# A change to a kernel

A Trainium2 kernel in Tile. Each change is traced through the code before it is run; then its result is given, and at the end why.

## The inputs

From the reference program:

~~~python
kernel_name = 'mk_gps_d1_gnn_r8_cf39e1'
~~~

The reference program's inputs, by name, type and shape:

~~~text
x: float32 [12500, 256]
src: int32 [200000]
dst: int32 [200000]
edge_weight: float32 [200000]
L0_gnn_W: float32 [256, 256]
L0_gnn_b: float32 [256]
L0_mix_Wqkv: float32 [1536, 256]
L0_mix_Wout: float32 [256, 512]
L0_mix_bout: float32 [256]
L0_ffn_gate_w: float32 [256, 8]
L0_ffn_gate_b: float32 [8]
L0_ffn_w1: float32 [8, 256, 1024]
L0_ffn_b1: float32 [8, 1024]
L0_ffn_w2: float32 [8, 1024, 256]
L0_ffn_b2: float32 [8, 256]
~~~

## The kernel

This version passes the check below. Parts that the changes do not touch are left out, as marked.

~~~python
from contextlib import ExitStack
import concourse.bass as bass
import concourse.tile as tile
from concourse import mybir
from concourse.bass import ds
from concourse._compat import with_exitstack
F32 = mybir.dt.float32
BF = mybir.dt.bfloat16
I32 = mybir.dt.int32
AF = mybir.ActivationFunctionType
OP = mybir.AluOpType
AX = mybir.AxisListType
PSUM = bass.MemoryType.PSUM
DRAM = bass.MemoryType.DRAM
Off = bass.IndirectOffsetOnAxis
N, D, NE = 12500, 256, 200000
# ... lines 17 to 23 stand in the diff
NS = NB + NB % 2
EB = 125
EC = NE // EB
# ... lines 27 to 37 stand in the diff
FMAX = 3.4028234663852886e38
MAGIC = 12582912.0
@with_exitstack
def gps_layer(ctx: ExitStack, tc: tile.TileContext, x, src, dst, ew, gW, gb, Wqkv, Wout, bout,
              gate_w, gate_b, w1, b1, w2, b2, out):
    nc = tc.nc
    V, S, G, T, SY = nc.vector, nc.scalar, nc.gpsimd, nc.tensor, nc.sync
    ctx.enter_context(tc.manual_schedule())
    cst = ctx.enter_context(tc.tile_pool(name="cst", bufs=1))
    dram = ctx.enter_context(tc.tile_pool(name="dram", bufs=1, space=DRAM))
# ... lines 48 to 54 stand in the diff
    dif = cst.tile([128, 128], I32, name="dif")
    G.iota(dif, pattern=[[1, 128]], base=0, channel_multiplier=-1)
    ident = cst.tile([128, 128], F32, name="ident")
    V.tensor_scalar(ident, dif, 0.0, None, op0=OP.is_equal)
    identb = cst.tile([128, 128], BF, name="identb")
    V.tensor_copy(identb, ident)
    lows = cst.tile([128, 128], BF, name="lows")
    V.tensor_scalar(lows, dif, 0.0, None, op0=OP.is_gt)
    lowi = cst.tile([128, 128], BF, name="lowi")
    V.tensor_scalar(lowi, dif, 0.0, None, op0=OP.is_ge)
    onesb = cst.tile([128, 128], BF, name="onesb")
    V.memset(onesb, 1.0)
    iof = cst.tile([128, 128], F32, name="iof")
    G.iota(iof, pattern=[[1, 128]], base=0, channel_multiplier=0, allow_small_or_imprecise_dtypes=True)
    iob = cst.tile([128, 128], BF, name="iob")
    V.tensor_copy(iob, iof)
    ut_i = cst.tile([128, CT, CT + 1], I32, name="ut_i")
    G.iota(ut_i, pattern=[[-1, CT], [1, CT + 1]], base=0, channel_multiplier=0)
    U = cst.tile([128, CT, CT + 1], BF, name="U")
    V.tensor_scalar(U, ut_i, 0.0, None, op0=OP.is_gt)
    bias = cst.tile([128, D], F32, name="bias")
    bias2 = cst.tile([128, D], F32, name="bias2")
    SY.dma_start(bias, bcast(gb, 128, D))
    SY.dma_start(bias2, bcast(bout, 128, D))
    V.tensor_add(bias, bias, bias2)
    epsc = cst.tile([128, 1], F32, name="epsc")
    V.memset(epsc, EPS)
    Mw = cst.tile([128, 2, D], F32, name="Mw")
    zr = cst.tile([128, 4096], F32, name="zr")
    G.memset(zr, 0.0)
    def zero_lists():
        flat = L_d.rearrange("a b -> (a b)")
        tot = LRR * 2
        per = tot // 128
        v = flat.rearrange("(p q) -> p q", p=128)
        for q in range(0, per, 4096):
            SY.dma_start(v[:, q:min(per, q + 4096)], zr[:, :min(per, q + 4096) - q])
    wp = ctx.enter_context(tc.tile_pool(name="wp", bufs=1))
    WgT = wp.tile([128, 2, D], F32, name="WgT")
    WkvT = wp.tile([128, 2, 2 * H * DH], F32, name="WkvT")
    WoT = wp.tile([128, 4, D], F32, name="WoT")
    Wq = wp.tile([128, 4, D], F32, name="Wq")
    with tc.tile_pool(name="pw", bufs=2) as pw, tc.tile_pool(name="pwp", bufs=2, space=PSUM) as pwp:
        wg = pw.tile([128, 2, D], F32, name="wg")
        SY.dma_start(wg, gW.rearrange("(a p) c -> p a c", p=128))
        SY.dma_start(Wq, Wqkv[0:512].rearrange("(a p) c -> p a c", p=128))
        wo = pw.tile([128, 2, 512], F32, name="wo")
        SY.dma_start(wo, Wout.rearrange("(a p) c -> p a c", p=128))
        cent = pw.tile([128, 128], F32, name="cent")
        V.tensor_copy(cent, ident)
        for h in range(2):
            hs = slice(h * 64, h * 64 + 64)
            V.tensor_scalar(cent[hs, hs], cent[hs, hs], -1.0 / DH, None, op0=OP.add)
        wkv = pw.tile([128, 8, D], F32, name="wkv")
        SY.dma_start(wkv, Wqkv[512:1536].rearrange("(a p) c -> p a c", p=128))
        for a in range(2):
            p = pwp.tile([128, 2, 128], F32, name="p")
            for c in range(2):
                T.transpose(p[:, c, :], wg[:, a, c * 128:(c + 1) * 128], ident)
            S.activation(WgT[:, :, a * 128:(a + 1) * 128], p, AF.Copy)
        for a in range(4):
            p = pwp.tile([128, 2, 128], F32, name="p")
            for c in range(2):
                T.transpose(p[:, c, :], wo[:, c, a * 128:(a + 1) * 128], ident)
            S.activation(WoT[:, a, :], p.rearrange("p a b -> p (a b)"), AF.Copy)
        for a in range(8):
            p = pwp.tile([128, 2, 128], F32, name="p")
            for c in range(2):
                T.matmul(p[:, c, :], wkv[:, a, c * 128:(c + 1) * 128], cent, start=True, stop=True)
            S.activation(WkvT[:, :, a * 128:(a + 1) * 128], p, AF.Copy)
    ecst = ctx.enter_context(ExitStack())
    ep = ecst.enter_context(tc.tile_pool(name="ep", bufs=1))
    key = ep.tile([EB, EC], F32, name="key")
    sbh = ep.tile([EB, EC], BF, name="sbh")
    wv = ep.tile([EB, EC], F32, name="wv")
    SY.dma_start(wv, ew.rearrange("(p c) -> p c", p=EB))
    with tc.tile_pool(name="ep0", bufs=1) as ep0:
        si = ep0.tile([EB, EC], I32, name="si")
        di = ep0.tile([EB, EC], I32, name="di")
        SY.dma_start(si, src.rearrange("(p c) -> p c", p=EB))
        SY.dma_start(di, dst.rearrange("(p c) -> p c", p=EB))
        sf = ep0.tile([EB, EC], F32, name="sf")
        sb = ep0.tile([EB, EC], F32, name="sb")
        V.tensor_copy(sf, si)
        V.tensor_scalar(sb, sf, 1.0 / B, -(B - 1) / (2 * B), op0=OP.mult, op1=OP.add)
        V.tensor_scalar(sb, sb, MAGIC, None, op0=OP.add)
        V.tensor_scalar(sb, sb, MAGIC, None, op0=OP.subtract)
        V.tensor_copy(sbh, sb)
        V.scalar_tensor_tensor(sf, sb, -float(B), sf, op0=OP.mult, op1=OP.add)
# ... lines 144 to 158 stand in the diff
        def sort_one(c):
            cs = slice(c * CT, (c + 1) * CT)
            O[c] = so.tile([EB, CT, NS], BF, name="O", bufs=4)
            V.tensor_tensor(O[c], iob[:EB, None, :NS].to_broadcast([EB, CT, NS]),
                            sbh[:, cs, None].to_broadcast([EB, CT, NS]), op=OP.is_equal)
        def sort_hot(c):
            pf = sps.tile([NS, CT + 1], F32, name="pf", bufs=2)
            for t in range(CT):
                T.matmul(pf, O[c][:, t, :], U[:EB, t, :], start=(t == 0), stop=(t == CT - 1))
            Of[c] = so.tile([EB, CT, NS], F32, name="Of", bufs=5)
            S.activation(Of[c], O[c], AF.Copy)
# ... lines 170 to 176 stand in the diff
            V.tensor_tensor(cnt[:, 1:2], cnt[:, 1:2], pf[:, CT:CT + 1], op=OP.max)
        def sort_count(c):
            cb[c] = so.tile([EB, CT, NS], BF, name="cb")
            for g in range(4):
                pc = sps.tile([EB, 4, NS], F32, name="pc", bufs=2)
                T.matmul(pc, lows[:EB, :EB], O[c][:, 4 * g:4 * g + 4, :], start=True, stop=False)
                for t in range(4):
                    T.matmul(pc[:, t, :], cc[c][:, 4 * g + t:4 * g + t + 1].to_broadcast([NS, EB]),
                             identb[:NS, :NS], start=False, stop=(t == 3))
                S.activation(cb[c][:, 4 * g:4 * g + 4, :], pc, AF.Copy)
        def sort_rank(c):
            cs = slice(c * CT, (c + 1) * CT)
            V.tensor_tensor(cb[c], cb[c], O.pop(c), op=OP.mult)
            f5 = so.tile([EB, CT, NS // 2], BF, name="f5")
            V.tensor_tensor(f5, cb[c][:, :, :NS // 2], cb[c][:, :, NS // 2:], op=OP.add)
            rk = so.tile([EB, CT], BF, name="rk")
            with nc.allow_low_precision("one term of the sum is not zero"):
                V.tensor_reduce(rk, f5, axis=AX.X, op=OP.add)
            R = so.tile([EB, CT, RC], BF, name="R")
            V.tensor_tensor(R, iob[:EB, None, :RC].to_broadcast([EB, CT, RC]),
                            rk[:, :, None].to_broadcast([EB, CT, RC]), op=OP.is_equal)
            Rm[c] = so.tile([EB, CT, RC, 2], F32, name="Rm", bufs=3)
            G.tensor_tensor(Rm[c][:, :, :, 0], R, key[:, cs, None].to_broadcast([EB, CT, RC]), op=OP.mult)
            G.tensor_tensor(Rm[c][:, :, :, 1], R, wv[:, cs, None].to_broadcast([EB, CT, RC]), op=OP.mult)
        def sort_place(c):
            pm = sps.tile([NS, RC, 2], F32, name="pm")
            for t in range(CT):
                T.matmul(pm, Of[c][:, t, :], Rm[c][:, t], start=(t == 0), stop=(t == CT - 1))
            ms = so.tile([NS, RC, 2], F32, name="ms", bufs=3)
# ... lines 206 to 212 stand in the diff
            for i in range(NCH + 5):
                if 0 <= i - 5 < NCH:
                    sort_store(i - 5, ms.pop(i - 5))
                if i < NCH:
                    sort_one(i)
                if 0 <= i - 1 < NCH:
                    sort_sum(i - 1, pf.pop(i - 1))
                    sort_count(i - 1)
                yield
                if 0 <= i - 4 < NCH:
                    ms[i - 4] = sort_place(i - 4)
                if i < NCH:
                    pf[i] = sort_hot(i)
# ... lines 226 to 278 stand in the diff
        V.tensor_scalar(ov[:, 1:2], cnt[:, 1:2], float(RC), None, op0=OP.is_gt)
        po = sps.tile([2, NS], F32, name="pf", bufs=2)
        T.matmul(po, ov, ident[:NS, :NS], start=True, stop=True)
        o1 = so.tile([2, 1], F32, name="o1")
        V.tensor_reduce(o1, po, axis=AX.X, op=OP.max)
        po2 = sps.tile([1, 2], F32, name="pm")
        T.matmul(po2, o1, ident[:2, :2], start=True, stop=True)
        o2 = so.tile([1, 1], F32, name="o2")
        V.tensor_reduce(o2, po2, axis=AX.X, op=OP.max)
        bad = cst.tile([1, 1], I32, name="bad")
        V.tensor_copy(bad, o2)
    ecst.close()
    badv = nc.values_load(bad[0:1, 0:1], min_val=0, max_val=1)
    with tc.If(badv > 0):
        with tc.tile_pool(name="fb", bufs=1) as fb, tc.tile_pool(name="fbp", bufs=1, space=PSUM) as fbp:
            zero_lists()
            with tc.For_i(0, EC) as i:
                s_i = fb.tile([EB, 1], I32, name="s_i")
                d_i = fb.tile([EB, 1], I32, name="d_i")
                w_i = fb.tile([EB, 1], F32, name="w_i")
                for t, a in ((s_i, src), (d_i, dst), (w_i, ew)):
                    SY.dma_start(t, a.rearrange("(c p) -> c p", p=EB)[ds(i, 1), :].rearrange("c p -> p c"))
                m = fb.tile([EB, D], F32, name="m")
                G.indirect_dma_start(out=m, out_offset=None, in_=z_d[:, :], in_offset=Off(ap=d_i[:, :1], axis=0))
                V.tensor_scalar(m, m, w_i, None, op0=OP.mult)
                s_f = fb.tile([EB, 1], F32, name="s_f")
                V.tensor_copy(s_f, s_i)
                pe = fbp.tile([EB, EB], F32, name="pe")
                T.matmul(pe, s_f.to_broadcast([EB, EB]), ident[:EB, :EB], start=True, stop=True)
                eq = fb.tile([EB, EB], F32, name="eq")
                V.tensor_scalar(eq, pe, s_f, None, op0=OP.is_equal)
                pq = fbp.tile([EB, D], F32, name="pq")
                T.matmul(pq, eq, m, start=True, stop=True)
                low = fb.tile([EB, EB], F32, name="low")
                V.tensor_scalar(low, dif[:EB, :EB], 0.0, None, op0=OP.is_lt)
                V.tensor_tensor(low, low, eq, op=OP.mult)
                du = fb.tile([EB, 1], F32, name="du")
                V.tensor_reduce(du, low, axis=AX.X, op=OP.add)
                V.tensor_scalar(du, du, BIG, None, op0=OP.mult)
                w_x = fb.tile([EB, 1], I32, name="w_x")
                V.tensor_tensor(w_x, du, s_f, op=OP.add)
                cur = fb.tile([EB, D], F32, name="cur")
                G.indirect_dma_start(out=cur, out_offset=None, in_=xr_d[:, :], in_offset=Off(ap=s_i[:, :1], axis=0))
                V.tensor_add(cur, cur, pq)
                G.indirect_dma_start(out=xr_d[:, :], out_offset=Off(ap=w_x[:, :1], axis=0), in_=cur, in_offset=None,
                                     bounds_check=N - 1, oob_is_err=False)
    rcst = ctx.enter_context(ExitStack())
    gp = rcst.enter_context(tc.tile_pool(name="gp", bufs=2))
    ap_ = rcst.enter_context(tc.tile_pool(name="ap_", bufs=2))
    rp = rcst.enter_context(tc.tile_pool(name="rp", bufs=2))
    ps = rcst.enter_context(tc.tile_pool(name="ps", bufs=1, space=PSUM))
    gwt = rp.tile([128, 2, E], F32, name="gwt", bufs=1)
    SY.dma_start(gwt, gate_w.rearrange("(a p) e -> p a e", p=128))
    gbt = rp.tile([128, E], F32, name="gbt", bufs=1)
    SY.dma_start(gbt, bcast(gate_b, 128, E))
    rev = rp.tile([128, E], F32, name="rev", bufs=1)
    V.tensor_scalar(rev, iof[:, :E], -1.0, float(E), op0=OP.mult, op1=OP.add)
    lim = rp.tile([128, E], F32, name="lim", bufs=1)
    V.tensor_scalar(lim, iof[:, :E], float(CAP), float(CAP), op0=OP.mult, op1=OP.add)
    base = rp.tile([128, E], F32, name="base", bufs=1)
    V.tensor_scalar(base, iof[:, :E], float(CAP), -1.0, op0=OP.mult, op1=OP.add)
    tok = rp.tile([128, 1], F32, name="tok", bufs=1)
    G.iota(tok, pattern=[[1, 1]], base=1, channel_multiplier=1, allow_small_or_imprecise_dtypes=True)
# ... lines 342 to 530 stand in the diff
        b1r = xw.tile([E * F // 128, 128], F32, name="b1r", bufs=1)
        SY.dma_start(b1r, b1.rearrange("e (f p) -> (e f) p", p=128))
        pb = xps.tile([128, 512], F32, name="pb", bufs=1)
        T.transpose(pb[:, :64], b1r, ident[:64, :64])
        b1t = xw.tile([128, E, F // 128], F32, name="b1t", bufs=1)
        S.activation(b1t.rearrange("p a b -> p (a b)"), pb[:, :64], AF.Copy)
        b2t = xw.tile([128, E * D], F32, name="b2t", bufs=1)
        SY.dma_start(b2t, bcast(b2, 128, E * D))
        for e in range(E):
            w1t = xw.tile([128, 2, F], F32, name="w1t")
            SY.dma_start(w1t, w1[e].rearrange("(a p) f -> p a f", p=128))
            w2t = xw.tile([128, 8, D], F32, name="w2t")
            SY.dma_start(w2t, w2[e].rearrange("(a p) d -> p a d", p=128))
            for s0 in range(0, CAP, 512):
                ns = min(512, CAP - s0)
                nt = (ns + 127) // 128
                rt = xp.tile([128, 4, RW], F32, name="rt")
                full = ns // 128
                r0 = e * CAP + s0
                if full:
                    SY.dma_start(rt[:, :full], rb_d[r0:r0 + full * 128].rearrange("(a p) c -> p a c", p=128))
                if ns % 128:
                    SY.dma_start(rt[:ns % 128, full], rb_d[r0 + full * 128:r0 + ns])
                xt = xp.tile([128, 2, 512], F32, name="ext")
                for i in range(nt):
                    n = min(128, ns - i * 128)
                    pt = xps.tile([128, 2, 128], F32, name="ept")
                    for c in range(2):
                        T.transpose(pt[:, c, :n], rt[:n, i, c * 128:(c + 1) * 128], ident[:n, :n])
                    S.activation(xt[:, :, i * 128:i * 128 + n], pt[:, :, :n], AF.Copy)
                hT = xp.tile([128, 8, 512], F32, name="hT")
                for f in range(8):
                    ph = xps.tile([128, 512], F32, name="ph")
                    for c in range(2):
                        T.matmul(ph[:, :ns], w1t[:, c, f * 128:(f + 1) * 128], xt[:, c, :ns],
                                 start=(c == 0), stop=(c == 1))
                    S.activation(hT[:, f, :ns], ph[:, :ns], AF.Relu, bias=b1t[:, e, f:f + 1])
                for i in range(nt):
                    n = min(128, ns - i * 128)
                    py = xps.tile([128, D], F32, name="epy")
                    for f in range(8):
                        T.matmul(py[:n], hT[:, f, i * 128:i * 128 + n], w2t[:, f, :], start=(f == 0), stop=(f == 7))
                    y = xp.tile([128, D], F32, name="y")
                    V.tensor_tensor(y[:n], py[:n], b2t[:n, e * D:(e + 1) * D], op=OP.add)
                    V.tensor_scalar(y[:n], y[:n], rt[:n, i, 2 * D:2 * D + 1], None, op0=OP.mult)
                    u = xp.tile([128, D], F32, name="u")
                    V.tensor_scalar(u[:n], y[:n], FMAX, 1.0e4, op0=OP.is_gt, op1=OP.mult)
                    v2 = xp.tile([128, D], F32, name="v2")
                    V.tensor_scalar(v2[:n], y[:n], -FMAX, -1.0e4, op0=OP.is_lt, op1=OP.mult)
                    V.tensor_tensor(u[:n], u[:n], v2[:n], op=OP.add)
                    fin = xp.tile([128, D], I32, name="fin")
                    V.tensor_scalar(fin[:n], y[:n], 0.0, 0.0, op0=OP.mult, op1=OP.is_equal)
                    V.copy_predicated(u[:n], fin[:n], y[:n])
                    V.tensor_tensor(u[:n], u[:n], rt[:n, i, D:2 * D], op=OP.add)
                    ti = xp.tile([128, 1], F32, name="ti")
                    V.tensor_scalar(ti[:n], rt[:n, i, 2 * D + 1:2 * D + 2], 0.0, BIG, op0=OP.is_equal, op1=OP.mult)
                    tj = xp.tile([128, 1], I32, name="tj")
                    V.scalar_tensor_tensor(tj[:n], rt[:n, i, 2 * D + 1:2 * D + 2], -1.0, ti[:n], op0=OP.add,
                                           op1=OP.add)
                    G.indirect_dma_start(out=out, out_offset=Off(ap=tj[:n, :1], axis=0), in_=u[:n], in_offset=None,
                                         bounds_check=N - 1, oob_is_err=False)
_INS = ["x", "src", "dst", "edge_weight", "L0_gnn_W", "L0_gnn_b", "L0_mix_Wqkv", "L0_mix_Wout", "L0_mix_bout",
        "L0_ffn_gate_w", "L0_ffn_gate_b", "L0_ffn_w1", "L0_ffn_b1", "L0_ffn_w2", "L0_ffn_b2"]
def kernel(**inputs):
# ... lines 595 to 599 left out
    for name in _INS:
        a = np.ascontiguousarray(inputs[name])
        arrays[f"in_{name}_dram"] = a
        args.append(nc.dram_tensor(f"in_{name}_dram", a.shape, mybir.dt.from_np(a.dtype), kind="ExternalInput").ap())
    args.append(nc.dram_tensor("out_0_dram", (N, D), F32, kind="ExternalOutput").ap())
# ... lines 605 to 608 left out
~~~

## The check

Each version is built for the chip and then run in the instruction-level simulator with its race detector on. The run must end, and the outputs must be finite and agree with the reference within bounds. A version can fail by a data race, a semaphore race, a deadlock, NaN or inf, wrong values, a read of memory that it has not written, or a refusal by the build. The simulator fills memory that was never written with NaN and refuses most reads of bytes that still belong to an earlier tile. Tile gives a tile its slot at its first write; tiles of one tag take their slots in the order in which the code first writes them, while other ready work may be reordered; a deadlock over slots is found when the kernel is built.

## Change 1, to the kernel above

~~~diff
--- before.py
+++ after.py
@@ -17,7 +17,7 @@
 H, DH = 8, 64
 E, F, CAP = 8, 1024, 1954
 EPS = 1e-5
-B = 122
+B = 116
 NB = -(-N // B)
 NL = N - (NB - 1) * B
 NP = NB * B
@@ -27,11 +27,11 @@
 CT = 16
 NCH = EC // CT
 RC = 48
-TB = 17
+TB = 16
 LCAP = TB * 128
 LROW = LCAP + RC
-LRR = -(-NS * LROW // 64) * 64
-GB = 10
+LRR = -(-NS * LROW // (64 * RC)) * 64 * RC
+GB = 12
 RW = 2 * D + 2
 RBR = -(-E * CAP // 128) * 128
 BIG = 1.0e6
@@ -48,7 +48,7 @@
     z_d = dram.tile([NP, D], F32, name="z_d")
     xr_d = dram.tile([NP, D], F32, name="xr_d")
     xt_d = dram.tile([NB, 128, 2 * B], F32, name="xt_d")
-    L_d = dram.tile([LRR, 2], F32, name="L_d")
+    L_d = dram.tile([LRR // RC, 2 * RC], F32, name="L_d")
     rb_d = dram.tile([RBR, RW], F32, name="rb_d")
     def bcast(ap, p, n, off=0):
         return bass.AP(tensor=ap.tensor, offset=ap.offset + off, ap=[[0, p], [1, n]])
@@ -144,15 +144,17 @@
         V.tensor_copy(key, di)
         V.scalar_tensor_tensor(key, key, 128.0, sf, op0=OP.mult, op1=OP.add)
     zero_lists()
-    rbz = rb_d.rearrange("a b -> (a b)").rearrange("(p q) -> p q", p=128)
-    perz = RBR * RW // 128
-    for q in range(0, perz, 4096):
-        n = min(perz, q + 4096) - q
-        SY.dma_start(rbz[:, q:q + n], zr[:, :n])
+    def zero_rows():
+        v = rb_d.rearrange("a b -> (a b)").rearrange("(p q) -> p q", p=128)
+        per = RBR * RW // 128
+        for q in range(0, per, 4096):
+            n = min(per, q + 4096) - q
+            SY.dma_start(v[:, q:q + n], zr[:, :n])
+            yield
     cnt = cst.tile([NS, 2], F32, name="cnt")
     V.memset(cnt, 0.0)
     lbase = cst.tile([NS, 1], F32, name="lbase")
-    G.iota(lbase, pattern=[[1, 1]], base=0, channel_multiplier=LROW, allow_small_or_imprecise_dtypes=True)
+    G.iota(lbase, pattern=[[1, 1]], base=0, channel_multiplier=2 * LROW, allow_small_or_imprecise_dtypes=True)
     with tc.tile_pool(name="so", bufs=2) as so, tc.tile_pool(name="zp", bufs=2) as zp, \
             tc.tile_pool(name="sps", bufs=1, space=PSUM) as sps:
         O, Of, cc, oi, cb, Rm = {}, {}, {}, {}, {}, {}
@@ -170,7 +172,9 @@
             cc[c] = so.tile([NS, CT], BF, name="cc")
             S.activation(cc[c], pf[:, :CT], AF.Copy)
             oi[c] = so.tile([NS, 1], I32, name="oi", bufs=6)
-            V.scalar_tensor_tensor(oi[c], cnt[:, 0:1], float(LCAP), lbase, op0=OP.min, op1=OP.add)
+            of = so.tile([NS, 1], F32, name="of")
+            V.tensor_scalar(of, cnt[:, 0:1], float(LCAP), 2.0, op0=OP.min, op1=OP.mult)
+            V.tensor_add(oi[c], of, lbase)
             return pf
         def sort_sum(c, pf):
             V.tensor_add(cnt[:, 0:1], cnt[:, 0:1], pf[:, CT:CT + 1])
@@ -206,7 +210,7 @@
             S.activation(ms, pm, AF.Copy)
             return ms
         def sort_store(c, ms):
-            G.indirect_dma_start(out=L_d[:, :], out_offset=Off(ap=oi.pop(c)[:, :1], axis=0),
+            G.indirect_dma_start(out=L_d[:, :], out_offset=Off(ap=oi.pop(c)[:, :1], axis=1),
                                  in_=ms.rearrange("p a b -> p (a b)"), in_offset=None)
         def sort_gen():
             pf, ms = {}, {}
@@ -226,53 +230,78 @@
                 if 0 <= i - 2 < NCH:
                     sort_rank(i - 2)
                 yield
+        def z_load(g, xg):
+            nb = min(4, NB - g)
+            xg[g] = zp.tile([B, 4, D], F32, name="xg", bufs=3)
+            if g + nb < NB:
+                SY.dma_start(xg[g][:, :nb], x[g * B:(g + nb) * B].rearrange("(b p) d -> p b d", p=B))
+                return
+            V.memset(xg[g][:, nb - 1], 0.0)
+            if nb > 1:
+                SY.dma_start(xg[g][:, :nb - 1], x[g * B:(NB - 1) * B].rearrange("(b p) d -> p b d", p=B))
+            SY.dma_start(xg[g][:NL, nb - 1], x[(NB - 1) * B:])
         def z_gen():
-            for g in range(0, NB, 4):
+            xg, mv, rs, xn, zs, pt = {}, {}, {}, {}, {}, {}
+            z_load(0, xg)
+            z_load(4, xg)
+            def stats(g):
                 nb = min(4, NB - g)
-                rows = slice(g * B, (g + nb) * B)
-                xg = zp.tile([B, 4, D], F32, name="xg")
-                if g + nb < NB:
-                    SY.dma_start(xg[:, :nb], x[rows].rearrange("(b p) d -> p b d", p=B))
-                else:
-                    V.memset(xg[:, nb - 1], 0.0)
-                    SY.dma_start(xg[:, :nb - 1], x[g * B:(NB - 1) * B].rearrange("(b p) d -> p b d", p=B))
-                    SY.dma_start(xg[:NL, nb - 1], x[(NB - 1) * B:])
+                if g + 8 < NB:
+                    z_load(g + 8, xg)
                 st = zp.tile([B, 4, 6], F32, name="st")
-                mv = zp.tile([B, 4, 2], F32, name="mv")
+                mv[g] = zp.tile([B, 4, 2], F32, name="mv")
                 for b in range(nb):
-                    V.bn_stats(st[:, b], xg[:, b])
+                    V.bn_stats(st[:, b], xg[g][:, b])
                 for b in range(nb):
-                    V.bn_aggr(mv[:, b], st[:, b])
-                rs = zp.tile([B, 4], F32, name="rs")
-                S.activation(rs[:, :nb], mv[:, :nb, 1], AF.Sqrt, bias=epsc[:B])
-                V.reciprocal(rs[:, :nb], rs[:, :nb])
-                xn = zp.tile([B, 4, D], F32, name="xn")
+                    V.bn_aggr(mv[g][:, b], st[:, b])
+                rs[g] = zp.tile([B, 4], F32, name="rs")
+                S.activation(rs[g][:, :nb], mv[g][:, :nb, 1], AF.Sqrt, bias=epsc[:B])
+            def norm(g):
+                nb = min(4, NB - g)
+                V.reciprocal(rs[g][:, :nb], rs[g][:, :nb])
+                xn[g] = zp.tile([B, 4, D], F32, name="xn")
                 for b in range(nb):
-                    V.tensor_scalar(xn[:, b], xg[:, b], mv[:, b, 0:1], rs[:, b:b + 1],
+                    V.tensor_scalar(xn[g][:, b], xg[g][:, b], mv[g][:, b, 0:1], rs[g][:, b:b + 1],
                                     op0=OP.subtract, op1=OP.mult)
                 xr = zp.tile([B, 4, D], F32, name="xr")
-                G.tensor_tensor(xr[:, :nb], xg[:, :nb], bias[:B, None, :].to_broadcast([B, nb, D]), op=OP.add)
-                SY.dma_start(xr_d[rows].rearrange("(b p) d -> p b d", p=B), xr[:, :nb])
+                G.tensor_tensor(xr[:, :nb], xg.pop(g)[:, :nb], bias[:B, None, :].to_broadcast([B, nb, D]), op=OP.add)
+                SY.dma_start(xr_d[g * B:(g + nb) * B].rearrange("(b p) d -> p b d", p=B), xr[:, :nb])
+                zs[g] = zp.tile([B, 4, D], F32, name="zs")
+            def turn(b):
+                p = sps.tile([128, 2, B], F32, name="pt", bufs=1)
+                for c in range(2):
+                    T.transpose(p[:, c, :], xn[b // 4 * 4][:, b % 4, c * 128:(c + 1) * 128], ident[:B, :B])
+                pt[b] = zp.tile([128, 2, B], F32, name="xt", bufs=3)
+                S.activation(pt[b], p, AF.Copy)
+                SY.dma_start(xt_d[b], pt[b].rearrange("p a b -> p (a b)"))
+            def mul(b):
+                g = b // 4 * 4
+                pz = sps.tile([B, D], F32, name="pz", bufs=1)
+                for c in range(2):
+                    T.matmul(pz, pt[b][:, c, :], WgT[:, c, :], start=(c == 0), stop=(c == 1))
+                S.activation(zs[g][:, b % 4], pz, AF.Copy)
+                if b == NB - 1 or b % 4 == 3:
+                    nb = min(4, NB - g)
+                    SY.dma_start(z_d[g * B:(g + nb) * B].rearrange("(b p) d -> p b d", p=B), zs[g][:, :nb])
+            for i in range(NB + 7):
+                if i % 4 == 0 and i < NB:
+                    stats(i)
+                if i % 4 == 2 and 0 <= i - 2 < NB:
+                    norm(i - 2)
+                if 0 <= i - 6 < NB:
+                    mul(i - 6)
+                if 0 <= i - 5 < NB:
+                    turn(i - 5)
                 yield
-                zs = zp.tile([B, 4, D], F32, name="zs")
-                for b in range(nb):
-                    pt = sps.tile([128, 2, B], F32, name="pt", bufs=1)
-                    for c in range(2):
-                        T.transpose(pt[:, c, :], xn[:, b, c * 128:(c + 1) * 128], ident[:B, :B])
-                    xt = zp.tile([128, 2, B], F32, name="xt", bufs=3)
-                    S.activation(xt, pt, AF.Copy)
-                    SY.dma_start(xt_d[g + b], xt.rearrange("p a b -> p (a b)"))
-                    pz = sps.tile([B, D], F32, name="pz", bufs=2)
-                    for c in range(2):
-                        T.matmul(pz, xt[:, c, :], WgT[:, c, :], start=(c == 0), stop=(c == 1))
-                    S.activation(zs[:, b], pz, AF.Copy)
-                    if b % 2:
-                        yield
-                SY.dma_start(z_d[rows].rearrange("(b p) d -> p b d", p=B), zs[:, :nb])
-        zg = z_gen()
-        for _ in sort_gen():
-            next(zg, None)
+        zg, zrg = z_gen(), zero_rows()
+        for i, _ in enumerate(sort_gen()):
+            if i >= 4:
+                next(zg, None)
+            if i > 40 and i % 4 == 0:
+                next(zrg, None)
         for _ in zg:
+            pass
+        for _ in zrg:
             pass
         ov = so.tile([NS, 2], F32, name="ov")
         V.tensor_scalar(ov[:, 0:1], cnt[:, 0:1], float(LCAP), None, op0=OP.is_gt)
@@ -342,189 +371,295 @@
     there = rp.tile([128, 1], F32, name="there", bufs=1)
     V.tensor_scalar(there, tok, float(NL), None, op0=OP.is_le)
     eb = {}
-    NEB = 56
-    def gather_gen():
-        for q in range(-(-NB // GB)):
-            ng = min(GB, NB - q * GB)
-            mt = gp.tile([128, GB, TB, 2], F32, name="mt")
-            lv = bass.AP(tensor=L_d.tensor, offset=L_d[q * GB * LROW:, :].offset,
-                         ap=[[2 * TB, 128], [2 * LROW, ng], [1, 2 * TB]])
-            SY.dma_start(mt[:, :ng].rearrange("p a b c -> p a (b c)"), lv)
-            ki = gp.tile([128, GB, TB], I32, name="ki")
-            V.tensor_copy(ki[:, :ng], mt[:, :ng, :, 0])
-            dsti = gp.tile([128, GB, TB], I32, name="dsti")
-            V.tensor_scalar(dsti[:, :ng], ki[:, :ng], 7, None, op0=OP.logical_shift_right)
-            V.tensor_scalar(ki[:, :ng], ki[:, :ng], 127, None, op0=OP.bitwise_and)
-            sl = gp.tile([128, GB, TB], F32, name="sl")
-            V.tensor_copy(sl[:, :ng], ki[:, :ng])
-            for j in range(ng):
-                b = q * GB + j
-                xb = gp.tile([B, D], F32, name="xb", bufs=3)
-                SY.dma_start(xb, xr_d[b * B:(b + 1) * B])
-                acc = ps.tile([B, D], F32, name="acc", bufs=2)
-                for t in range(TB):
-                    g = gp.tile([128, D], F32, name="g", bufs=10)
-                    G.indirect_dma_start(out=g, out_offset=None, in_=z_d[:, :],
-                                         in_offset=Off(ap=dsti[:, j, t:t + 1], axis=0))
-                    s1 = gp.tile([128, B], F32, name="s1", bufs=4)
-                    V.tensor_scalar(s1, iof[:, :B], sl[:, j, t:t + 1], mt[:, j, t, 1:2],
-                                    op0=OP.is_equal, op1=OP.mult)
-                    T.matmul(acc, s1, g, start=(t == 0), stop=(t == TB - 1))
-                    yield None
-                eb[b] = gp.tile([B, D], F32, name="eb", bufs=NEB)
-                V.tensor_tensor(eb[b], acc, xb, op=OP.add)
-                yield b
+    NEB = 60
+    NT = NB * TB
+    LEAD = 10
+    mt, dsti, sl, acc, gt, st1 = {}, {}, {}, {}, {}, {}
+    def lists(q):
+        ng = min(GB, NB - q * GB)
+        mt[q] = gp.tile([128, GB, TB, 2], F32, name="mt", bufs=3)
+        lv = bass.AP(tensor=L_d.tensor, offset=L_d.offset + q * GB * LROW * 2,
+                     ap=[[2 * TB, 128], [2 * LROW, ng], [1, 2 * TB]])
+        SY.dma_start(mt[q][:, :ng].rearrange("p a b c -> p a (b c)"), lv)
+        ki = gp.tile([128, GB, TB], I32, name="ki")
+        V.tensor_copy(ki[:, :ng], mt[q][:, :ng, :, 0])
+        dsti[q] = gp.tile([128, GB, TB], I32, name="dsti", bufs=3)
+        V.tensor_scalar(dsti[q][:, :ng], ki[:, :ng], 7, None, op0=OP.logical_shift_right)
+        V.tensor_scalar(ki[:, :ng], ki[:, :ng], 127, None, op0=OP.bitwise_and)
+        sl[q] = gp.tile([128, GB, TB], F32, name="sl", bufs=3)
+        V.tensor_copy(sl[q][:, :ng], ki[:, :ng])
+    def fetch(i):
+        b, t = divmod(i, TB)
+        q, j = divmod(b, GB)
+        gt[i] = gp.tile([128, D], F32, name="g", bufs=LEAD + 2)
+        G.indirect_dma_start(out=gt[i], out_offset=None, in_=z_d[:, :], in_offset=Off(ap=dsti[q][:, j, t:t + 1], axis=0))
+    def select(i):
+        b, t = divmod(i, TB)
+        q, j = divmod(b, GB)
+        st1[i] = gp.tile([128, B], F32, name="s1", bufs=5)
+        V.tensor_scalar(st1[i], iof[:, :B], sl[q][:, j, t:t + 1], mt[q][:, j, t, 1:2], op0=OP.is_equal, op1=OP.mult)
+    xb = {}
+    def add(i):
+        b, t = divmod(i, TB)
+        if t == 0:
+            xb[b] = gp.tile([B, D], F32, name="xb", bufs=3)
+            SY.dma_start(xb[b], xr_d[b * B:(b + 1) * B])
+            acc[b] = ps.tile([B, D], F32, name="acc", bufs=2)
+        T.matmul(acc[b], st1.pop(i), gt.pop(i), start=(t == 0), stop=(t == TB - 1))
+    def keep(b):
+        eb[b] = gp.tile([B, D], F32, name="eb", bufs=NEB)
+        V.tensor_tensor(eb[b], acc.pop(b), xb.pop(b), op=OP.add)
     def attn_gen():
         dots = ps.tile([128, 4, 128], F32, name="dots")
-        for b in range(NB):
-            xt = ap_.tile([128, 2, B], F32, name="axt", bufs=3)
-            SY.dma_start(xt.rearrange("p a b -> p (a b)"), xt_d[b])
-            ss = ap_.tile([B, 16], F32, name="ss")
-            pk = []
-            sq = ap_.tile([B, 16, DH], F32, name="sq")
-            kv = ap_.tile([B, 2, 512], F32, name="kv")
-            for u in range(2):
-                p = ps.tile([B, 512], F32, name="kvp", bufs=2)
-                pk.append(p)
-                for c in range(2):
-                    T.matmul(p, xt[:, c, :], WkvT[:, c, u * 512:(u + 1) * 512], start=(c == 0), stop=(c == 1))
-                S.activation(sq[:, u * 8:u * 8 + 8, :].rearrange("p a b -> p (a b)"), p, AF.Square)
-                if u == 0:
-                    S.activation(kv[:, 0], p, AF.Copy)
-                yield
-            V.tensor_reduce(ss, sq, axis=AX.X, op=OP.add)
-            V.tensor_scalar(ss, ss, 1.0 / DH, EPS, op0=OP.mult, op1=OP.add)
-            V.tensor_tensor(ss[:, :8], ss[:, :8], ss[:, 8:], op=OP.mult)
-            S.activation(ss[:, :8], ss[:, :8], AF.Sqrt)
-            V.reciprocal(ss[:, :8], ss[:, :8])
-            V.tensor_tensor(kv[:, 1].rearrange("p (a b) -> p a b", a=8), pk[1].rearrange("p (a b) -> p a b", a=8),
-                            ss[:, :8, None].to_broadcast([B, 8, DH]), op=OP.mult)
-            yield
-            for h in range(4):
+        xt, sq, kv, ss = {}, {}, {}, {}
+        def load(b):
+            xt[b] = ap_.tile([128, 2, B], F32, name="axt", bufs=4)
+            SY.dma_start(xt[b].rearrange("p a b -> p (a b)"), xt_d[b])
+        def half(b, u):
+            if u == 0:
+                kv[b] = ap_.tile([B, 2, 512], F32, name="kv", bufs=3)
+                sq[b] = ap_.tile([B, 16, DH], F32, name="sq")
+            p = ps.tile([B, 512], F32, name="kvp", bufs=2)
+            for c in range(2):
+                T.matmul(p, xt[b][:, c, :], WkvT[:, c, u * 512:(u + 1) * 512], start=(c == 0), stop=(c == 1))
+            S.activation(sq[b][:, u * 8:u * 8 + 8, :].rearrange("p a b -> p (a b)"), p, AF.Square)
+            S.activation(kv[b][:, u], p, AF.Copy)
+        def var(b):
+            ss[b] = ap_.tile([B, 16], F32, name="ss")
+            V.tensor_reduce(ss[b], sq.pop(b), axis=AX.X, op=OP.add)
+            V.tensor_scalar(ss[b], ss[b], 1.0 / DH, EPS, op0=OP.mult, op1=OP.add)
+            V.tensor_tensor(ss[b][:, :8], ss[b][:, :8], ss[b][:, 8:], op=OP.mult)
+            S.activation(ss[b][:, :8], ss[b][:, :8], AF.Sqrt)
+        def scale(b):
+            s = ss.pop(b)
+            V.reciprocal(s[:, :8], s[:, :8])
+            v = kv[b][:, 1].rearrange("p (a b) -> p a b", a=8)
+            V.tensor_tensor(v, v, s[:, :8, None].to_broadcast([B, 8, DH]), op=OP.mult)
+        def dot(b, hh):
+            for h in hh:
                 hs = slice(h * 128, h * 128 + 128)
-                T.matmul(dots[:, h, :], kv[:, 0, hs], kv[:, 1, hs], start=(b == 0 and h == 0),
+                T.matmul(dots[:, h, :], kv[b][:, 0, hs], kv[b][:, 1, hs], start=(b == 0 and h == 0),
                          stop=(b == NB - 1 and h == 3), skip_group_check=True)
-            yield
+        load(0)
+        load(1)
+        for i in range(NB + 2):
+            if i + 2 < NB:
+                load(i + 2)
+            if i < NB:
+                half(i, 0)
+            yield 1750
+            if 0 <= i - 1 < NB:
+                var(i - 1)
+            yield 0
+            if 0 <= i - 2 < NB:
+                dot(i - 2, (0, 1))
+            yield 440
+            if i < NB:
+                half(i, 1)
+            yield 1750
+            if 0 <= i - 1 < NB:
+                scale(i - 1)
+            yield 0
+            if 0 <= i - 2 < NB:
+                dot(i - 2, (2, 3))
+            yield 440
         db = ap_.tile([128, 4, 128], F32, name="db", bufs=1)
         V.memset(db, 0.0)
         for u in range(2):
             us = slice(u * 64, u * 64 + 64)
             S.activation(db[us, :, us], dots[us, :, us], AF.Copy, scale=1.0 / N)
         Tt = ap_.tile([128, 4, D], F32, name="Tt", bufs=1)
+        yield 0
         for h in range(4):
             p = ps.tile([128, D], F32, name="kvp", bufs=2)
             T.matmul(p, db[:, h, :], Wq[:, h, :], start=True, stop=True)
             S.activation(Tt[:, h, :], p, AF.Copy)
-            yield
+            yield 440
         for c in range(2):
             p = ps.tile([128, D], F32, name="kvp", bufs=2)
             for h in range(4):
                 T.matmul(p, Tt[:, h, c * 128:(c + 1) * 128], WoT[:, h, :], start=(h == 0), stop=(h == 3))
             S.activation(Mw[:, c, :], p, AF.Copy)
-            yield
-    RG = 5
+            yield 1750
+    RG = 4
+    NG = NB // RG
+    assert NG * RG == NB
     def route_gen():
-        for q in range(-(-NB // RG)):
-            nr = min(RG, NB - q * RG)
-            last = (q + 1) * RG >= NB
-            row = rp.tile([B, RG, RW], F32, name="row")
-            st = rp.tile([B, RG, 6], F32, name="rst")
-            mv = rp.tile([B, RG, 2], F32, name="rmv")
-            rs = rp.tile([B, RG], F32, name="rrs")
-            lg = rp.tile([B, RG, E], F32, name="lg")
-            for j in range(nr):
-                b = q * RG + j
-                while b not in eb:
-                    yield False
-                xt = rp.tile([128, 2, B], F32, name="rxt", bufs=3)
-                SY.dma_start(xt.rearrange("p a b -> p (a b)"), xt_d[b])
-                py = ps.tile([B, D], F32, name="py")
-                for c in range(2):
-                    T.matmul(py, xt[:, c, :], Mw[:, c, :], start=(c == 0), stop=(c == 1))
-                V.tensor_tensor(row[:, j, D:2 * D], py, eb.pop(b), op=OP.add)
-                V.bn_stats(st[:, j], row[:, j, D:2 * D])
-                V.bn_aggr(mv[:, j], st[:, j])
-                yield True
-            S.activation(rs[:, :nr], mv[:, :nr, 1], AF.Sqrt, bias=epsc[:B])
-            V.reciprocal(rs[:, :nr], rs[:, :nr])
-            for j in range(nr):
+        A = {}
+        def bc(a):
+            return a[:, :, None].to_broadcast([B, RG, E])
+        def bce(a):
+            return a[:B, None, :].to_broadcast([B, RG, E])
+        def load(b):
+            A["xt", b] = rp.tile([128, 2, B], F32, name="rxt", bufs=5)
+            SY.dma_start(A["xt", b].rearrange("p a b -> p (a b)"), xt_d[b])
+        def mix(b):
+            q, j = divmod(b, RG)
+            if j == 0:
+                A["row", q] = rp.tile([B, RG, RW], F32, name="row", bufs=4)
+                A["mv", q] = rp.tile([B, RG, 2], F32, name="rmv", bufs=3)
+            row = A["row", q]
+            if b + 2 < NB:
+                load(b + 2)
+            py = ps.tile([B, D], F32, name="kvp", bufs=2)
+            xt = A.pop(("xt", b))
+            for c in range(2):
+                T.matmul(py, xt[:, c, :], Mw[:, c, :], start=(c == 0), stop=(c == 1))
+            A["py", b] = py
+        def stat(b):
+            q, j = divmod(b, RG)
+            row = A["row", q]
+            V.tensor_tensor(row[:, j, D:2 * D], A.pop(("py", b)), eb.pop(b), op=OP.add)
+            st = rp.tile([B, 6], F32, name="rst")
+            V.bn_stats(st, row[:, j, D:2 * D])
+            V.bn_aggr(A["mv", q][:, j], st)
+            if j == RG - 1:
+                A["rs", q] = rp.tile([B, RG], F32, name="rrs")
+                S.activation(A["rs", q], A["mv", q][:, :, 1], AF.Sqrt, bias=epsc[:B])
+                if q < NG - 1:
+                    SY.dma_start(out[q * RG * B:(q + 1) * RG * B].rearrange("(b p) d -> p b d", p=B),
+                                 row[:, :, D:2 * D])
+                else:
+                    SY.dma_start(out[q * RG * B:(NB - 1) * B].rearrange("(b p) d -> p b d", p=B),
+                                 row[:, :RG - 1, D:2 * D])
+                    SY.dma_start(out[(NB - 1) * B:], row[:NL, RG - 1, D:2 * D])
+        def norm(q):
+            rs, mv, row = A.pop(("rs", q)), A.pop(("mv", q)), A["row", q]
+            V.reciprocal(rs, rs)
+            for j in range(RG):
                 V.tensor_scalar(row[:, j, :D], row[:, j, D:2 * D], mv[:, j, 0:1], rs[:, j:j + 1],
                                 op0=OP.subtract, op1=OP.mult)
-                pt = ps.tile([128, 2, B], F32, name="py")
-                for c in range(2):
-                    T.transpose(pt[:, c, :], row[:, j, c * 128:(c + 1) * 128], ident[:B, :B])
-                lt = rp.tile([128, 2, B], F32, name="lt")
-                S.activation(lt, pt, AF.Copy)
-                pl = ps.tile([B, E], F32, name="pl")
-                for c in range(2):
-                    T.matmul(pl, lt[:, c, :], gwt[:, c, :], start=(c == 0), stop=(c == 1))
-                V.tensor_tensor(lg[:, j], pl, gbt[:B], op=OP.add)
-                yield True
-            nf = nr - 1 if last else nr
-            SY.dma_start(out[q * RG * B:(q * RG + nf) * B].rearrange("(b p) d -> p b d", p=B), row[:, :nf, D:2 * D])
-            if last:
-                SY.dma_start(out[(NB - 1) * B:], row[:NL, nf, D:2 * D])
-                if nr < RG:
-                    V.memset(lg[:, nr:], 0.0)
+        def turn(q, j):
+            p = ps.tile([128, 2, B], F32, name="pt")
+            for c in range(2):
+                T.transpose(p[:, c, :], A["row", q][:, j, c * 128:(c + 1) * 128], ident[:B, :B])
+            A["lt", q, j] = rp.tile([128, 2, B], F32, name="lt", bufs=3)
+            S.activation(A["lt", q, j], p, AF.Copy)
+        def logit(q, j):
+            if j == 0:
+                A["pl", q] = ps.tile([B, RG + 1, E], F32, name="pl")
+            lt = A.pop(("lt", q, j))
+            for c in range(2):
+                T.matmul(A["pl", q][:, j], lt[:, c, :], gwt[:, c, :], start=(c == 0), stop=(c == 1))
+        def soft(q):
+            lg = A["lg", q] = rp.tile([B, RG, E], F32, name="lg", bufs=3)
+            V.tensor_tensor(lg, A.pop(("pl", q))[:, :RG], bce(gbt), op=OP.add)
             m = rp.tile([B, RG], F32, name="m")
-            t3 = rp.tile([B, RG, E], F32, name="t3")
-            oh = rp.tile([B, RG, E], F32, name="oh")
-            ohb = rp.tile([B, 2 * RG + 1, E], BF, name="ohb")
-            sm = rp.tile([B, RG], F32, name="sm")
-            pr = row[:, :, 2 * D]
-            def bc(a):
-                return a[:, :, None].to_broadcast([B, RG, E])
-            def bce(a):
-                return a[:B, None, :].to_broadcast([B, RG, E])
             V.tensor_reduce(m, lg, axis=AX.X, op=OP.max)
             V.tensor_tensor(lg, lg, bc(m), op=OP.subtract)
             S.activation(lg, lg, AF.Exp)
+        def pick(q):
+            lg, row = A.pop(("lg", q)), A["row", q]
+            pr = row[:, :, 2 * D]
+            sm = rp.tile([B, RG], F32, name="sm")
+            t3 = rp.tile([B, RG, E], F32, name="t3")
             V.tensor_reduce(sm, lg, axis=AX.X, op=OP.add)
             V.reciprocal(sm, sm)
             V.tensor_tensor(lg, lg, bc(sm), op=OP.mult)
             V.tensor_reduce(pr, lg, axis=AX.X, op=OP.max)
             V.tensor_tensor(t3, lg, bc(pr), op=OP.is_equal)
             V.tensor_tensor(t3, t3, bce(rev), op=OP.mult)
-            V.tensor_reduce(m, t3, axis=AX.X, op=OP.max)
-            V.tensor_tensor(oh, bce(rev), bc(m), op=OP.is_equal)
-            if last:
-                V.tensor_scalar(oh[:, nf], oh[:, nf], there[:B], None, op0=OP.mult)
-                if nr < RG:
-                    V.memset(oh[:, nr:], 0.0)
+            V.tensor_reduce(sm, t3, axis=AX.X, op=OP.max)
+            oh = A["oh", q] = rp.tile([B, RG, E], F32, name="oh", bufs=3)
+            V.tensor_tensor(oh, bce(rev), bc(sm), op=OP.is_equal)
+            if q == NG - 1:
+                V.tensor_scalar(oh[:, RG - 1], oh[:, RG - 1], there[:B], None, op0=OP.mult)
+            ohb = A["ohb", q] = rp.tile([B, 2 * RG + 1, E], BF, name="ohb")
             V.memset(ohb, 0.0)
             V.tensor_copy(ohb[:, RG:2 * RG], oh)
-            yield True
-            pp = ps.tile([B, RG + 1, E], F32, name="pl")
+        def place(q):
+            ohb = A.pop(("ohb", q))
+            pp = A["pp", q] = ps.tile([B, RG + 1, E], F32, name="dots")
             T.matmul(pp, lowi[:B, :B], ohb[:, RG:], start=True, stop=False)
             for d in range(1, RG + 1):
                 T.matmul(pp, onesb[:B, :B], ohb[:, RG - d:2 * RG + 1 - d], start=False, stop=(d == RG))
+        def slot(q):
+            pp, oh, row = A.pop(("pp", q)), A.pop(("oh", q)), A["row", q]
+            t3 = rp.tile([B, RG, E], F32, name="t4")
+            s = rp.tile([B, RG], F32, name="rsl")
+            m = rp.tile([B, RG], F32, name="rsm")
             V.tensor_tensor(t3, pp[:, :RG], bce(base), op=OP.add)
             V.tensor_tensor(base[:B], base[:B], pp[:, RG], op=OP.add)
             V.tensor_tensor(t3, t3, oh, op=OP.mult)
-            sl = rp.tile([B, RG], F32, name="rsl")
-            V.tensor_reduce(sl, t3, axis=AX.X, op=OP.add)
+            V.tensor_reduce(s, t3, axis=AX.X, op=OP.add)
             V.tensor_tensor(t3, oh, bce(lim), op=OP.mult)
             V.tensor_reduce(m, t3, axis=AX.X, op=OP.add)
-            V.tensor_tensor(m, sl, m, op=OP.is_ge)
-            si = rp.tile([B, RG], I32, name="rsi")
-            V.scalar_tensor_tensor(si, m, BIG, sl, op0=OP.mult, op1=OP.add)
-            for j in range(nr):
+            V.tensor_tensor(m, s, m, op=OP.is_ge)
+            si = A["si", q] = rp.tile([B, RG], I32, name="rsi", bufs=3)
+            V.scalar_tensor_tensor(si, m, BIG, s, op0=OP.mult, op1=OP.add)
+            for j in range(RG):
                 V.tensor_scalar(row[:, j, 2 * D + 1:2 * D + 2], tok[:B], float((q * RG + j) * B), None, op0=OP.add)
-            for j in range(nr):
-                G.indirect_dma_start(out=rb_d[:, :], out_offset=Off(ap=si[:, j:j + 1], axis=0), in_=row[:, j],
-                                     in_offset=None, bounds_check=E * CAP - 1, oob_is_err=False)
-            yield True
+        def send(q, j):
+            G.indirect_dma_start(out=rb_d[:, :], out_offset=Off(ap=A["si", q][:, j:j + 1], axis=0),
+                                 in_=A["row", q][:, j], in_offset=None, bounds_check=E * CAP - 1, oob_is_err=False)
+        load(0)
+        load(1)
+        for i in range(NG + 4):
+            def ok(k):
+                return 0 <= i - k < NG
+            for j in range(RG):
+                b = i * RG + j
+                while b < NB and b not in eb:
+                    yield None
+                if ok(0):
+                    mix(b)
+                    yield 870
+                if ok(1):
+                    if j == 0:
+                        norm(i - 1)
+                        yield 0
+                    turn(i - 1, j)
+                    yield 300
+                if ok(3):
+                    send(i - 3, j)
+                if ok(0):
+                    stat(b)
+                    yield 0
+                if ok(2):
+                    if j == 0:
+                        soft(i - 2)
+                    if j == 1:
+                        pick(i - 2)
+                    if j == 2:
+                        place(i - 2)
+                    if j == 3:
+                        slot(i - 2)
+                    yield 100
+                if ok(1):
+                    logit(i - 1, j)
+                    yield 60
     ag, rg = attn_gen(), route_gen()
-    attn_done = False
-    for b in gather_gen():
-        if not attn_done:
-            attn_done = next(ag, "end") == "end"
-        else:
-            next(rg, None)
-    for _ in ag:
-        pass
-    for _ in rg:
-        pass
+    bg = ag
+    SLOT, OWN = 1040, 435
+    credit = 0
+    lists(0)
+    for i in range(min(LEAD, NT)):
+        fetch(i)
+    select(0)
+    select(1)
+    for i in range(NT):
+        if i % (GB * TB) == GB * TB // 2 and i // (GB * TB) + 1 < -(-NB // GB):
+            lists(i // (GB * TB) + 1)
+        if i + LEAD < NT:
+            fetch(i + LEAD)
+        if i + 2 < NT:
+            select(i + 2)
+        add(i)
+        if i % TB == 1 and i > TB:
+            keep(i // TB - 1)
+        credit = min(credit + SLOT - OWN, 2000)
+        while credit > 0 and bg is not None:
+            c = next(bg, "end")
+            if c == "end":
+                bg = rg if bg is ag else None
+            elif c is None:
+                break
+            else:
+                credit -= c
+    keep(NB - 1)
+    for bg in (ag, rg):
+        for _ in bg:
+            pass
     rcst.close()
     with tc.tile_pool(name="xw", bufs=2) as xw, tc.tile_pool(name="xp", bufs=2) as xp, \
             tc.tile_pool(name="xps", bufs=2, space=PSUM) as xps:
~~~

### Trace

1. Hunks in order.
 - Constants: B=116, TB=16, GB=12, and LRR rounded to 64*RC.
 - `L_d` becomes [LRR//RC, 96].
 - `rb_d` zeroing becomes the generator `zero_rows`.
 - `lbase` multiplier is doubled. `oi` is built through a new tile `of`. The list scatter uses axis=1.
 - `z_gen` is pipelined: `xg` has 3 slots, `pz` has 1.
 - The gather is split into `lists/fetch/select/add/keep`.
 - Attention and routing are staged, with tags `kvp`, `pt`, `pl` and `dots`. A credit loop drives them.

2. Constants. NB=ceil(12500/116)=108, NS=108, NL=12500-107*116=88, NP=12528. LCAP=2048, LROW=2096. NS*LROW=226368, and 226368/3072=73.7, so LRR=227328 and `L_d` is [4736, 96]. `zero_lists`: 454656/128=3552 exactly, one DMA. NG=27 and 27*4=108, so the assert holds; 108/12=9 list groups, all full.

3. Bucketing. `sb` rounds (s-57.5)/116; the fraction stays within ±0.4957, so fp32 error near 108 (about 1e-5) cannot flip it. Keys stay below 1.6M, exact. The mean bucket holds 1856 edges with deviation near 43 if src is uniform; the drawn distribution is not printed. Overflow above 2048 sets `bad` and takes the fallback, which clears the lists, so either route gives values.

4. Are scatter addresses right? Old index: row, times 2 elements. New: `op0=OP.min, op1=OP.mult` with 2.0 gives 2*min(cnt,2048), plus 4192*s. With axis=1 the stride is one element, so the element offset is 2*(s*2096+cnt), the old one. The largest is 4192*107+4096=452640, and 96 more gives 452736, below 454656. Bucket s ends at most at 4192*(s+1), so rows of one DMA do not overlap. fp32 is exact, and the int32 write is of whole numbers. The payload is 96 elements, now exactly one row of `L_d`. The Trainium skill does not say how the axis is taken by the builder; the index exceeds the axis length 96, yet no `bounds_check` is given. This remains a moderate risk.

5. `oi` timing: `sort_sum(i-1)` precedes `sort_hot(i)`, so `cnt` covers chunks 0..i-1. `of` is written immediately before its read, in 2 slots. The gather reads offset q*12*2096*2, 32 elements per partition, 128*32=4096=2*LCAP: inside a bucket. `L_d.offset` is a new attribute read, where earlier code took the offset from a slice; `L_d.tensor` was already used.

6. `zero_rows`: RBR=15744, per=123*514=63222, giving 16 pieces. `sort_gen` yields 210 times, so about 42 calls are available after 40, and a final loop drains the rest. All are traced before any `send`.

7. `z_gen` slots. `xg`: 0 and 4 loaded first, 8 at i=0; 12 at i=4 reuses xg[0], whose last reader `norm(0)` was traced at i=2. `xn`: norm(8) at i=10, last turn(3) at i=8. `zs`: zs[8] is first written at i=14 and zs[0] is stored at i=9. `pt[b]` is written at i=b+5 and read at b+6, 3 slots. Last: mul(107) at i=113, range 115. For g=104: memset of block 3, then rows 104..106 and 88 rows of the last. PSUM: pf 2, pc 2, pm, pt, pz = 7 banks.

8. Gather rings. `g`: tiles i..i+10 live, 11 of 12. `s1`: 3 of 5. `acc`: keep(b-1) is traced at t=1 of block b, so acc[b+1] finds acc[b-1] read. First keep at i=17 keeps 0; i=1 is excluded by `i > TB`; the last is `keep(NB - 1)`. `lists(q+1)` comes at slot 96 of 192, well before fetch leads by 10. With 3 slots, mt[q-2] is long done.

9. Can `eb` deadlock? It has 60 slots; keep(60) needs stat(0) traced before it. Attention costs 110*4380+1760+3500=487060. Credit gives 605 per trip, 9680 per block, so attention ends near block 50.3. keep(60) is traced at i=977, block 61. Routing begins near block 51 and costs 1330 per block, so it consumes about seven blocks per gathered block and catches up. The cap of 2000 only discards credit after a `None`. No cycle over slots.

10. Attention, iteration i. kv[i], kv[i-1], kv[i-2] live in 3 slots; `dot(i-2,(2,3))` precedes half(i+1,0). `sq[i-1]` is read by var(i-1) before sq[i+1]. scale(i-1) runs one iteration after half(i-1,1) and before dot(i-1). `axt` 3 live of 4. `dots` keeps one start, at b=0,h=0. PSUM skill page: start clears bits across the bank, and the others overwrite where clear, then add. Nothing else starts in that bank until the `db` copies have read it; `pp` comes in routing, after attention ends.

11. Routing. `py(b)` is read by stat(b) in the same j, 2 `kvp` slots. row[i] is first written at stat; row[i-4]'s last `send` was in iteration i-1: 4 slots suffice. `pl`: soft(i-2) at j=0 precedes logit(i-1,0). Each logit group closes before the next start; by the PSUM page start clears bits, not data, so j=0..2 survive. place precedes slot, slot precedes send in the next iteration, and `rsi` has 3 slots. All 514 columns are written: D by norm, D by stat, one by pick, one by slot.

12. Rank matmuls: ohb has 9 rows, slices RG-d..2RG+1-d are 5 wide for d=1..4; pp[:,4] is the column total, added to `base` on 116 partitions. The last block is masked by `there` and stored as 88 rows. Its padding rows are zero plus bias, finite.

13. PSUM: acc 2, dots, kvp 2, pt, pl = 7 banks. SBUF in bytes: cst 25056, wp 18432, gp 10752+3072+12288+2400+61440=89952, ap_ 30464, rp 42752. The total is 206656 against about 212,800; it fits by about 6,200. The sort phase is near 180 KiB.

14. Engines: new GpSimd work touches no PSUM; PSUM readers are Vector and Scalar; Vector reads one PSUM input at a time (`acc` with `xb`, `pp` with `base`). The second half of kv is now scaled from SBUF.

15. Weighing. No fault was found. The riskiest new access is the axis=1 scatter into `L_d`, closed by the offset equality of step 4 with `channel_multiplier=2 * LROW`; next is the `eb` ring, closed by the pace in step 9. The forecast is a pass, with remaining doubt over builder handling of the axis and the narrow SBUF margin.

Verdict before the run: it passes the check (chance of passing: 77 in 100).

### Result

The version passed the check.

## Why change 1 passed

A near version deadlocked:

~~~text
DeadlockException: Deadlock detected!
Tile pl_20158 (needed by I-20159, InstMatmult from kernel.py::573) is waiting for a slot of tag 'pl' (without tag= or offset=, a tile's tag is its name) of pool 'ps' (bufs=1); all of that tag's slots are held by pl_20083.
Tile g_20222 (needed by I-20225, InstDMACopy from kernel.py::395) is waiting for a slot of tag 'g' (without tag= or offset=, a tile's tag is its name) of pool 'gp' (bufs=12); all of that tag's slots are held by g_19979, g_20005, g_20014, g_20042, g_20049, g_20076, g_20091, g_20103, g_20135, g_20147, g_20171, g_20183.
If the tiles on a line above must be live at the same time, raise bufs= for their tag or give some of them another tag.
[cut]
~~~

From that version to this one:

~~~diff
--- before.py
+++ after.py
@@ -570,5 +570,5 @@
         def place(q):
             ohb = A.pop(("ohb", q))
-            pp = A["pp", q] = ps.tile([B, RG + 1, E], F32, name="pl")
+            pp = A["pp", q] = ps.tile([B, RG + 1, E], F32, name="dots")
             T.matmul(pp, lowi[:B, :B], ohb[:, RG:], start=True, stop=False)
             for d in range(1, RG + 1):
~~~

The tightest place is the PSUM tile of `place(q)`. In the passing version it is `ps.tile([B, RG + 1, E], F32, name="dots")`; the near version differs only in `name="pl"`.

With `pl`, the single slot is already taken. In iteration i, `logit(i - 1, 0)` first writes `A["pl", q]` at j=0. Logits for j=2 and j=3 and `soft` in iteration i+1 still need it. `place(i - 2)` comes at j=2, before them in code order, and asks for the same slot. Its matmul cannot start, and since `tc.manual_schedule()` makes each engine issue in the written order, the later logit matmuls, traced after it on the same engine, cannot run to free the slot.

The message fits: the waiting `pl_20158` is needed by `InstMatmult`, and `pl_20083` holds the slot. That the held tile is the logit tile is likely; the message does not name it. The `g_20222` wait is likely a consequence: `add` matmuls queued behind `place` never free the 12 `g` tiles.

With `dots` the slot is idle. `bg = rg if bg is ag else None` starts routing only after attention is exhausted, by which point the `db` copies have read the accumulator. `slot(i - 2)` at j=3 reads each `pp` before the next `place`. The rule, one slot per `bufs=1` tag until its last reader, comes from the message and the code.

On a chip. No chip run of this version is shown, and a pass in the simulator leaves that open.

The trace in hindsight. The forecast was right. Steps 10 and 11 decided it: step 10 places `pp` after attention in the `dots` bank, and step 11 has "`place` precedes slot" and `soft` before the next `logit`. Neither says that `pp` under `pl` would meet a live logit tile, and step 15 ranked other accesses as the riskiest, so the real risk was only partly closed.



The result settles that the builder accepts `axis=1`, that `L_d.offset` resolves, and that SBUF suffices. Step 3 leaves the drawn distribution of `src` open.

To carry over. When software-pipelined stages take PSUM tiles from a `bufs=1` tag, list for each tag the first write and last read across neighbouring iterations, and check that no other stage first writes that tag in between.
